# A change to a kernel

A Trainium2 kernel in raw Bass. Each change is traced through the code before it is run; then its result is given, and at the end why.

## The inputs

The reference program's inputs, by name, type and shape:

~~~text
x: float32 [3327, 256]
adj: float32 [3327, 3327]
L0_gnn_W1: float32 [64, 256]
L0_gnn_W2: float32 [64, 64]
L0_gnn_W3: float32 [64, 256]
L0_gnn_U1: float32 [2, 256, 256]
L0_gnn_U2: float32 [2, 256, 256]
L0_gnn_ln_g: float32 [256]
L0_gnn_ln_b: float32 [256]
L0_ffn_gamma: float32 [256]
L0_ffn_beta: float32 [256]
L0_ffn_Wr: float32 [256, 8]
L0_ffn_br: float32 [8]
L0_ffn_W1: float32 [8, 256, 512]
L0_ffn_b1: float32 [8, 512]
L0_ffn_W2: float32 [8, 512, 256]
L0_ffn_b2: float32 [8, 256]
~~~

## The kernel

This version passes the check below. Parts that the changes do not touch are left out, as marked.

~~~python
import concourse.bass as bass
from concourse import mybir
from contextlib import ExitStack
F32 = mybir.dt.float32
I32 = mybir.dt.int32
ALU = mybir.AluOpType
AX = mybir.AxisListType
ACT = mybir.ActivationFunctionType
P = 128
N = 3327
T = -(-N // P)
NP = T * P
LAST = N - (T - 1) * P
D = 256
DK = D // P
DA = 64
TOP_P = 0.9
EPS = 1e-5
CH = 512
CHUNKS = [(c, min(CH, NP - c)) for c in range(0, NP, CH)]
G8 = 8
NC8 = T * G8
WIN0 = 32
WIN = 64
HALVINGS = 3
AIM = 0.3 * WIN
TOP = 16.5
LN16 = 2.772588722239781
MAGIC = 12582912.0
HALF = T // 2
GROUPS = [(g, min(4, T - g)) for g in range(0, T, 4)]
E8 = 8
HID = 512
HC = HID // P
def run_turns(eng, turn):
# ... lines 36 to 40 left out
    for k in range(T - 2, T + 2):
        turn(k, k % 2)
def there(i):
    return not isinstance(i, int) or 0 <= i < T
def reach(eng, semaphore, value):
    if not isinstance(value, int) or value > 0:
        eng.wait_ge(semaphore, value)
def build(nc, a, out):
    ctx = ExitStack()
    with ctx:
        gnn = ctx.enter_context(ExitStack())
        def sb(name, shape, dt=F32):
            return gnn.enter_context(nc.sbuf_tensor(name, shape, dt))
        def sb2(name, shape, dt=F32):
            return ctx.enter_context(nc.sbuf_tensor(name, shape, dt))
        def pb(name, cols=512):
            return ctx.enter_context(nc.psum_tensor(name, [P, cols], F32))
        def sem(name):
            return ctx.enter_context(nc.semaphore(name))
        h_dram = nc.dram_tensor("h_dram", (P, T, D), F32, kind="Internal").ap()
        X0 = sb("X0", [P, T, D + 1])
        Xf1 = sb("Xf1", [P, T, D + 1])
        Xa1 = sb("Xa1", [P, T, D])
        QK = sb("QK", [P, NP])
# ... lines 65 to 85 left out
        wq_ps, wq_ok, xn_ok, xt_ps, xt_ok, qk_ps, qk_ok, c1 = (sem(n) for n in (
            "wq_ps", "wq_ok", "xn_ok", "xt_ps", "xt_ok", "qk_ps", "qk_ok", "c1"))
        xall = Xf1[:, :, 0:D]
        with nc.Block() as block:
            @block.sync
            def _(sp):
                sp.dma_start(xall, a["x"].rearrange("(t p) d -> p t d", p=P)).then_inc(x_in, 16)
                sp.dma_start(W1[:, :], a["W1"]).then_inc(w_in, 16)
                sp.dma_start(W2T[:, :], a["W2T"]).then_inc(w_in, 16)
                sp.dma_start(WqkT[:, :, 0:DA], a["W3T"].rearrange("(k p) n -> p k n", p=P)).then_inc(w_in, 16)
                sp.dma_start(U1T[:, :, :, :], a["U1T"].rearrange("s (k p) n -> p s k n", p=P)).then_inc(w_in, 16)
                sp.dma_start(U2T[:, :, :, :], a["U2T"].rearrange("s (k p) n -> p s k n", p=P)).then_inc(w_in, 16)
                sp.wait_ge(w_in, 80)
            @block.gpsimd
            def _(pool):
                pool.memset(ident[:, :], 0.0).then_inc(id0, 1)
                pool.wait_ge(id0, 1)
                pool.affine_select(out=ident[:, :], in_=ident[:, :], compare_op=ALU.not_equal, fill=1.0,
                                   base=0, pattern=[[-1, P]], channel_multiplier=1).then_inc(id1, 1)
            @block.vector
            def _(dve):
                dve.memset(X0[:, :, D:D + 1], 1.0)
                dve.wait_ge(x_in, 16)
                for t in range(T):
                    last = dve.bn_stats(stat[:, t, :], xall[:, t, :])
                last.then_inc(c1, 1)
                dve.wait_ge(c1, 1)
                for t in range(T):
                    last = dve.bn_aggr(mv[:, t, :], stat[:, t, :])
                last.then_inc(c1, 1)
                dve.wait_ge(c1, 2)
                dve.tensor_scalar(rstd[:, :], mv[:, :, 1], EPS, None, ALU.add).then_inc(st_ok, 1)
                dve.wait_ge(sq_ok, 1)
                dve.reciprocal(rstd[:, :], rstd[:, :]).then_inc(c1, 1)
                dve.wait_ge(wq_ps, 1)
                dve.tensor_copy(WqkT[:, :, DA:P], psM[:, 0:P].rearrange("p (k n) -> p k n", k=DK)).then_inc(wq_ok, 1)
                dve.wait_ge(c1, 3)
                for t in range(T):
                    dve.tensor_scalar(X0[:, t, 0:D], xall[:, t, :], mv[:, t, 0:1], rstd[:, t:t + 1],
                                      ALU.subtract, ALU.mult).then_inc(xn_ok, 1)
                dve.wait_ge(xn_ok, T)
                dve.memset(Xf1[:, :, D:D + 1], 1.0)
            @block.scalar
            def _(act):
                act.wait_ge(st_ok, 1)
                act.activation(rstd[:, :], rstd[:, :], ACT.Sqrt).then_inc(sq_ok, 1)
                for t in range(T):
                    act.wait_ge(xt_ps, t + 1)
                    if t >= 1:
                        act.wait_ge(qk_ps, t)
                    act.copy(xT[:, 0:DK, :], psT[t % 2][:, 0:D].rearrange("p (k n) -> p k n", k=DK)).then_inc(xt_ok, 1)
                    act.wait_ge(qk_ps, t + 1)
                    act.copy(QK[:, t * P:(t + 1) * P], psL[t % 2][:, 0:P]).then_inc(qk_ok, 1)
            @block.tensor
            def _(pe):
                pe.wait_ge(w_in, 80)
                for k in range(DK):
                    last = pe.matmul(psM[:, k * DA:(k + 1) * DA], W1[:, k * P:(k + 1) * P], W2T[:, :],
                                     start=True, stop=True)
                last.then_inc(wq_ps, 1)
                pe.wait_ge(id1, 1)
                pe.wait_ge(wq_ok, 1)
                for t in range(T):
                    pe.wait_ge(xn_ok, t + 1)
                    if t >= 2:
                        pe.wait_ge(xt_ok, t - 1)
                    for k in range(DK):
                        last = pe.transpose(psT[t % 2][:, k * P:(k + 1) * P], X0[:, t, k * P:(k + 1) * P], ident[:, :])
                    last.then_inc(xt_ps, 1)
                    pe.wait_ge(xt_ok, t + 1)
                    if t >= 2:
                        pe.wait_ge(qk_ok, t - 1)
                    for k in range(DK):
                        last = pe.matmul(psL[t % 2][:, 0:P], WqkT[:, k, :], xT[:, k, :], start=(k == 0), stop=(k == DK - 1))
                    last.then_inc(qk_ps, 1)
        L = sb("L", [P, NP])
        E = sb("E", [P, 2, NP])
        M = sb("M", [P, NP])
        adj = sb("adj", [P, 2, HALF, P])
        AT = sb("AT", [P, 2, 4, P])
        CL = sb("CL", [P, 2, NC8])
        CE = sb("CE", [P, 2, NC8])
        U = sb("U", [P, WIN])
# ... lines 169 to 172 left out
        S = sb("S", [P, 2])
        st = sb("st", [P, 4])
        new = sb("new", [P, 4])
        und = sb("und", [P, 4], I32)
        hiF = sb("hiF", [P, 2])
        tF = sb("tF", [P, 2])
        loF = sb("loF", [P, 2])
        sm = sb("sm", [P, 16])
        gei = sb("gei", [P, 2], I32)
        fl = sb("fl", [P, 32])
        flT = sb("flT", [P, 32])
        fr = sb("fr", [P, 1])
        fg = sb("fg", [1, 4])
        open_i = sb("open_i", [1, 1], I32)
        sinv = sb("sinv", [P, 2])
        rinv = sb("rinv", [P, 1])
        hx = sb("hx", [P, 2, D])
        def step(s):
            Xf, Xa = (X0, X0) if s == 0 else (Xf1, Xa1)
            qk = QK if s == 0 else QKn
            adj_in = [sem(f"adj_in{h}_{s}") for h in range(2)]
            hx_in = [sem(f"hx_in{h}_{s}") for h in range(2)]
            (adj_used, qw_ok, lg_ps, lg_ev, cl_ok, e_ok, a_ok, t_ps,
             t_ev, at_used, xw_ok, xt_ps, xt_ok, z_ps, h_ok, h_out, ce_ok, ch, g_ok, pch, probe_ok, probed, probed0, s_ok) = (
                sem(f"{name}_{s}") for name in (
                    "adj_used", "qw_ok", "lg_ps", "lg_ev", "cl_ok", "e_ok", "a_ok", "t_ps",
                    "t_ev", "at_used", "xw_ok", "xt_ps", "xt_ok", "z_ps", "h_ok", "h_out", "ce_ok", "ch", "g_ok", "pch", "probe_ok", "probed", "probed0", "s_ok"))
            NCH = len(CHUNKS)
            NG = len(GROUPS)
            with nc.Block() as block:
                @block.sync
                def _(sp):
                    for h in range(2):
                        sp.dma_start(adj[:, h, :, :], a["adjT"][0, :, h * HALF:(h + 1) * HALF, :]).then_inc(adj_in[h], 16)
                    with sp.Fori(1, T) as i:
                        for h in range(2):
                            free = sp.snap(i * 2 - 1 + h)
                            src = a["adjT"][bass.ds(i, 1), :, h * HALF:(h + 1) * HALF, :]
                            sp.wait_ge(adj_used, free)
                            sp.dma_start(adj[:, h, :, :], src.rearrange("a p j n -> p (a j) n")).then_inc(adj_in[h], 16)
                @block.gpsimd
                def _(pool):
                    n = [0]
                    def link(ins):
                        n[0] += 1
                        ins.then_inc(pch, 1)
                        pool.wait_ge(pch, n[0])
                    q = lambda k: pm[:, k:k + 1]
                    def guess(i, p):
                        TG, LT, GE = q(0), q(1), q(2)
                        pool.sem_clear(pch)
                        n[0] = 0
                        pool.wait_ge(s_ok, 1)
                        pool.sem_clear(s_ok)
                        pool.tensor_scalar(TG, SG[:, 0:1], TOP_P, None, ALU.mult)
                        pool.tensor_scalar(loG[:, 1:2], SG[:, 0:1], 0.95, None, ALU.mult)
                        pool.memset(tb[:, 0:1], TOP)
                        pool.memset(hiG[:, 1:2], 0.0)
                        link(pool.tensor_scalar(q(3), SG[:, 0:1], (1 - TOP_P) * 0.9 / NP, None, ALU.mult))
                        pool.tensor_copy(hiG[:, 0:1], tb[:, 0:1].bitcast(I32))
                        link(pool.tensor_copy(loG[:, 0:1], q(3).bitcast(I32)))
                        for r in range(HALVINGS):
                            link(pool.tensor_tensor(q(3), hiG[:, 0:1], loG[:, 0:1], ALU.add))
                            pool.tensor_scalar(tG[:, 0:1], q(3), 0.5, None, ALU.mult)
                            link(pool.tensor_scalar(tb[:, 0:1].bitcast(I32), q(3), 0.5, None, ALU.mult))
                            pool.tensor_scalar(ntb[:, 0:1], tb[:, 0:1], -1.0, None, ALU.mult).then_inc(probe_ok, 1)
                            pool.wait_ge(probed0, 1)
                            pool.sem_clear(probed0)
                            pool.wait_ge(probed, 1)
                            pool.sem_clear(probed)
                            link(pool.tensor_scalar(q(4), pr[:, 1:2], float(N), 0.5, ALU.add, ALU.mult))
                            link(pool.tensor_tensor(q(4), q(4), tb[:, 0:1], ALU.mult))
                            link(pool.tensor_tensor(tG[:, 1:2], q(4), pr[:, 0:1], ALU.add))
                            pool.tensor_scalar(LT, tG[:, 1:2], TG, None, ALU.is_lt)
                            pool.tensor_scalar(GE, tG[:, 1:2], TG, None, ALU.is_ge)
                            pool.tensor_tensor(dG[:, 0:2], tG[:, :], loG[:, :], ALU.subtract)
                            link(pool.tensor_tensor(dG[:, 2:4], tG[:, :], hiG[:, :], ALU.subtract))
                            pool.tensor_scalar(dG[:, 0:2], dG[:, 0:2], GE, None, ALU.mult)
                            link(pool.tensor_scalar(dG[:, 2:4], dG[:, 2:4], LT, None, ALU.mult))
                            pool.tensor_tensor(loG[:, :], loG[:, :], dG[:, 0:2], ALU.add)
                            link(pool.tensor_tensor(hiG[:, :], hiG[:, :], dG[:, 2:4], ALU.add))
                        link(pool.tensor_copy(tb[:, 0:1].bitcast(I32), hiG[:, 0:1]))
                        pool.tensor_tensor(q(5), loG[:, 1:2], hiG[:, 1:2], ALU.subtract)
                        pool.tensor_tensor(q(6), loG[:, 0:1], hiG[:, 0:1], ALU.subtract)
                        pool.tensor_tensor(q(4), TG, hiG[:, 1:2], ALU.subtract)
                        link(pool.tensor_scalar(q(3), tb[:, 0:1], AIM, None, ALU.mult))
                        pool.memset(q(7), -1.0)
                        pool.tensor_scalar(q(5), q(5), 1e-9, None, ALU.max)
                        link(pool.tensor_tensor(q(4), q(4), q(3), ALU.subtract))
                        link(pool.tensor_tensor(q(5), q(5), q(7), ALU.pow))
                        link(pool.tensor_tensor(q(4), q(4), q(5), ALU.mult))
                        link(pool.tensor_scalar(q(4), q(4), 0.0, 0.98, ALU.max, ALU.min))
                        link(pool.tensor_tensor(q(4), q(4), q(6), ALU.mult))
                        link(pool.tensor_tensor(q(4), q(4), hiG[:, 0:1], ALU.add))
                        pool.tensor_copy(aimed[:, p:p + 1].bitcast(I32), q(4)).then_inc(g_ok, 1)
                    def put(i, p):
                        dst = h_dram[:, bass.ds(i, 1), :]
                        pool.wait_ge(h_ok, i + 1)
                        pool.dma_start(dst, hb[:, p:p + 1, :]).then_inc(h_out, 16)
                    if s == 0:
                        with pool.Fori(0, T // 2) as m:
                            put(m * 2, 0)
                            put(m * 2 + 1, 1)
                    else:
                        for p in range(2):
                            pool.dma_start(hx[:, p:p + 1, :], h_dram[:, p:p + 1, :]).then_inc(hx_in[p], 16)
                        guess(0, 0)
                        guess(1, 1)
                        guess(2, 0)
                        with pool.Fori(0, T // 2 - 2) as m:
                            for p in range(2):
                                put(m * 2 + p, p)
                                pool.dma_start(hx[:, p:p + 1, :], h_dram[:, bass.ds(m * 2 + 2 + p, 1), :]).then_inc(hx_in[p], 16)
                                guess(m * 2 + 3 + p, 1 - p)
                        put(T - 4, 0)
                        pool.dma_start(hx[:, 0:1, :], h_dram[:, T - 2:T - 1, :]).then_inc(hx_in[0], 16)
                        guess(T - 1, 1)
                        put(T - 3, 1)
                        pool.dma_start(hx[:, 1:2, :], h_dram[:, T - 1:T, :]).then_inc(hx_in[1], 16)
                        put(T - 2, 0)
                        put(T - 1, 1)
                    pool.wait_ge(h_out, 16 * T)
                @block.tensor
                def _(pe):
                    def turned(i, p, g):
                        g0, n = GROUPS[g]
                        reach(pe, t_ev, i * NG + g - 1)
                        for y in range(n):
                            last = pe.transpose(psT[(p * NG + g) % 2][:, y * P:(y + 1) * P],
                                                E[:, p, (g0 + y) * P:(g0 + y + 1) * P], ident[:, :])
                        last.then_inc(t_ps, 1)
                    def attend(i, p, between):
                        pe.wait_ge(a_ok, i + 1)
                        turned(i, p, 0)
                        for g, (g0, n) in enumerate(GROUPS):
                            if g + 1 < NG:
                                turned(i, p, g + 1)
                            if g == 1:
                                between()
                            pe.wait_ge(t_ev, i * NG + g + 1)
                            if g == 0:
                                reach(pe, xw_ok, i)
                            for y in range(n):
                                jt = g0 + y
                                last = pe.matmul(psA[:, 0:D], AT[:, (p * NG + g) % 2, y, :], Xa[:, jt, 0:D],
                                                 start=(jt == 0), stop=(jt == T - 1))
                            last.then_inc(at_used, 1)
                    def post_turn(i, p):
                        pe.wait_ge(xw_ok, i + 1)
                        reach(pe, h_ok, i)
                        for y in range(4):
                            last = pe.transpose(psM[:, y * P:(y + 1) * P], xw[:, p, y // 2, (y % 2) * P:(y % 2 + 1) * P],
                                                ident[:, :])
                        last.then_inc(xt_ps, 1)
                    def post_products(i):
                        pe.wait_ge(xt_ok, i + 1)
                        for y in range(4):
                            w = U1T if y < 2 else U2T
                            last = pe.matmul(psM[:, 0:D], xT[:, y, :], w[:, s, y % 2, :], start=(y == 0), stop=(y == 3))
                        if s == 0:
                            for k in range(DK):
                                last = pe.matmul(psM[:, D:D + P], WqkT[:, k, :], xT[:, 2 + k, :], start=(k == 0), stop=(k == 1))
                        last.then_inc(z_ps, 1)
                    def diffuse(i, p):
                        reach(pe, xw_ok, i - 1)
                        for h in range(2):
                            pe.wait_ge(adj_in[h], i * 16 + 16)
# ... lines 340 to 344 left out
                    def logits(i, p):
                        pe.wait_ge(qw_ok, i + 1)
                        for c, (c0, w) in enumerate(CHUNKS):
                            reach(pe, lg_ev, i * NCH + c - 1)
                            pe.matmul(psL[(p * NCH + c) % 2][:, 0:w], qw[:, p, :], qk[0:DA, c0:c0 + w],
                                      start=True, stop=True).then_inc(lg_ps, 1)
                    def turn(k, p):
                        if there(k - 2):
                            post_turn(k - 2, p)
                        if there(k - 1):
                            attend(k - 1, 1 - p, lambda: post_products(k - 2) if there(k - 2) else None)
                        elif there(k - 2):
                            post_products(k - 2)
                        if there(k):
                            diffuse(k, p)
                        if there(k + 2):
                            logits(k + 2, p)
                    run_turns(pe, turn)
                @block.scalar
                def _(act):
                    def candidates(i, p):
                        act.wait_ge(cl_ok, i + 1)
                        act.activation(CE[:, p, :], CL[:, p, :], ACT.Exp, bias=nm[:, p:p + 1]).then_inc(ce_ok, 1)
                    def exponentials(i, p):
                        act.wait_ge(cl_ok, i + 1)
                        reach(act, t_ps, (i - 1) * NG)
                        act.activation(E[:, p, 0:N], L[:, 0:N], ACT.Exp, bias=nm[:, p:p + 1],
                                       accum_out=S[:, p:p + 1]).then_inc(e_ok, 1)
                    def probe(i, p):
                        act.wait_ge(e_ok, i + 1)
                        act.copy(SG[:, 0:1], S[:, p:p + 1]).then_inc(s_ok, 1)
                        for r in range(HALVINGS):
                            act.wait_ge(probe_ok, i * HALVINGS + r + 1)
                            act.activation(QK[:, 0:N], E[:, p, 0:N], ACT.Relu, bias=ntb[:, 0:1],
                                           accum_out=pr[:, 0:1]).then_inc(probed0, 1)
                            act.activation(X0[:, :, :].rearrange("p t d -> p (t d)")[:, 0:N], E[:, p, 0:N], ACT.Sign, bias=ntb[:, 0:1],
                                           accum_out=pr[:, 1:2]).then_inc(probed, 1)
                    def take_logits(i, p):
                        act.copy(qw[:, p, :], qk[DA:P, bass.ds(i * P, P)]).then_inc(qw_ok, 1)
                        if there(i - 1):
                            act.wait_ge(e_ok, i)
                        for c, (c0, w) in enumerate(CHUNKS):
                            act.wait_ge(lg_ps, i * NCH + c + 1)
                            act.copy(L[:, c0:c0 + w], psL[(p * NCH + c) % 2][:, 0:w]).then_inc(lg_ev, 1)
                    def take_turned(i, p, g):
                        g0, n = GROUPS[g]
                        gb = (p * NG + g) % 2
                        act.wait_ge(t_ps, i * NG + g + 1)
                        reach(act, at_used, i * NG + g - 1)
                        act.copy(AT[:, gb, 0:n, :], psT[gb][:, 0:n * P].rearrange("p (y n) -> p y n", y=n)).then_inc(t_ev, 1)
                    def take_rows(i):
                        act.wait_ge(xt_ps, i + 1)
                        reach(act, z_ps, i)
                        act.copy(xT[:, :, :], psM[:, :].rearrange("p (y n) -> p y n", y=4)).then_inc(xt_ok, 1)
                    def turn(k, p):
                        if there(k - 2):
                            take_rows(k - 2)
                        if there(k - 1):
                            for g in range(NG):
                                take_turned(k - 1, 1 - p, g)
                        if there(k + 1):
                            if s == 0:
                                candidates(k + 1, 1 - p)
                            exponentials(k + 1, 1 - p)
                            if s == 1:
                                probe(k + 1, 1 - p)
                        if there(k + 2):
                            take_logits(k + 2, p)
                    run_turns(act, turn)
                @block.vector
                def _(dve):
                    n = [0]
                    def link(ins):
                        n[0] += 1
                        ins.then_inc(ch, 1)
                        dve.wait_ge(ch, n[0])
                    def fresh():
                        dve.sem_clear(ch)
                        n[0] = 0
                    c = lambda k: sm[:, k:k + 1]
                    def largest(i, p):
                        fresh()
                        dve.wait_ge(lg_ev, (i + 1) * NCH)
                        link(dve.memset(c(15), 0.0))
                        if s == 0:
                            for t in range(T):
                                w = P if t < T - 1 else LAST
                                last = dve.max(CL[:, p, t * G8:(t + 1) * G8], L[:, t * P:t * P + w])
                            link(last)
                            link(dve.tensor_reduce(c(15), CL[:, p, :], AX.X, ALU.max))
                        else:
                            link(dve.tensor_reduce(c(15), L[:, 0:N], AX.X, ALU.max))
                        dve.tensor_scalar(nm[:, p:p + 1], c(15), -1.0, LN16, ALU.mult, ALU.add).then_inc(cl_ok, 1)
                    def window(C, W, TT, Fh):
                        link(dve.tensor_reduce(c(1), C[:, G8 - 1:NC8:G8], AX.X, ALU.max))
                        for r in range(W // G8):
                            link(dve.max(U[:, r * G8:(r + 1) * G8], C))
                            if r < W // G8 - 1:
                                link(dve.match_replace(C, U[:, r * G8:(r + 1) * G8], C, 0.0))
                        link(dve.tensor_tensor_scan(cum[:, 0:W], ones[:, 0:W], U[:, 0:W], Fh, ALU.mult, ALU.add))
                        link(dve.scalar_tensor_tensor(wv[:, 0:W], cum[:, 0:W], TT, U[:, 0:W], ALU.is_ge, ALU.mult))
                        dve.tensor_reduce(c(2), wv[:, 0:W], AX.X, ALU.max)
                        link(dve.tensor_tensor(c(3), U[:, W - 1:W], c(1), ALU.max))
                        dve.tensor_tensor(new[:, 3:4], c(2), c(3), ALU.is_le)
                        link(dve.tensor_tensor(new[:, 0:1], c(2), c(3), ALU.max))
                        link(dve.scalar_tensor_tensor(wv[:, 0:W], U[:, 0:W], new[:, 0:1], U[:, 0:W], ALU.is_gt, ALU.mult,
                                                      accum_out=c(4)))
                        link(dve.scalar_tensor_tensor(wv[:, 0:W], U[:, 0:W], new[:, 0:1], U[:, 0:W], ALU.is_ge, ALU.mult,
                                                      accum_out=c(5)))
                        link(dve.tensor_scalar(new[:, 1:3], sm[:, 4:6], Fh, None, ALU.add))
# ... lines 455 to 462 left out
                    def still():
                        return dve.value_load(open_i[0:1, 0:1])
# ... lines 465 to 492 left out
                    def select(i, p):
                        TT = c(0)
# ... lines 495 to 504 left out
                        else:
                            dve.wait_ge(g_ok, i + 1)
                            dve.tensor_copy(tF[:, 0:1], aimed[:, p:p + 1])
                            dve.memset(hiF[:, 0:1], TOP)
# ... lines 509 to 514 left out
                        with dve.While(still):
                            fresh()
                            for _ in range(HALVINGS):
# ... lines 518 to 520 left out
                                link(dve.scalar_tensor_tensor(M[:, :], E[:, p, :], tF[:, 0:1], E[:, p, :],
                                                              ALU.is_ge, ALU.mult, accum_out=tF[:, 1:2]))
                                bracket(TT)
                            link(dve.scalar_tensor_tensor(c(6), hiF[:, 0:1], -AIM, TT, ALU.mult, ALU.add))
                            dve.tensor_tensor(c(7), loF[:, 1:2], hiF[:, 1:2], ALU.subtract)
                            link(dve.tensor_tensor(c(6), c(6), hiF[:, 1:2], ALU.subtract))
                            link(dve.tensor_scalar(c(7), c(7), 1e-9, None, ALU.max))
                            link(dve.reciprocal(c(7), c(7)))
                            link(dve.tensor_tensor(c(6), c(6), c(7), ALU.mult))
                            link(dve.tensor_scalar(c(6), c(6), 0.0, 0.98, ALU.max, ALU.min))
                            link(dve.tensor_copy(c(8), hiF[:, 0:1].bitcast(I32)))
                            link(dve.scalar_tensor_tensor(c(7), loF[:, 0:1].bitcast(I32), 1.0, c(8), ALU.mult, ALU.subtract))
                            dve.tensor_tensor(c(9), c(6), c(7), ALU.mult)
                            link(dve.tensor_scalar(c(7), c(7), -512.0, None, ALU.is_ge))
                            link(dve.scalar_tensor_tensor(geo[:, 0:1], c(6), 0.0, c(7), ALU.is_le, ALU.max))
                            link(dve.tensor_tensor(tF[:, 0:1].bitcast(I32), c(8), c(9), ALU.add))
                            link(dve.copy_predicated(tF[:, 0:1], geo[:, 0:1], hiF[:, 0:1]))
                            below(p, TT)
                            any_row(st[:, 3:4])
                        fresh()
                    def keep(i, p):
                        TT, v, Fg, Fe = c(0), st[:, 0:1], st[:, 1:2], st[:, 2:3]
                        dve.tensor_tensor(c(2), Fe, Fg, ALU.subtract)
                        dve.tensor_tensor(c(3), TT, Fg, ALU.subtract)
                        link(dve.reciprocal(c(1), v))
                        link(dve.tensor_scalar(sm[:, 2:4], sm[:, 2:4], c(1), None, ALU.mult))
                        dve.tensor_scalar(c(10), c(2), MAGIC, -MAGIC, ALU.add, ALU.add)
                        link(dve.tensor_scalar(c(4), c(3), MAGIC, -MAGIC, ALU.add, ALU.add))
                        dve.tensor_scalar(c(10), c(10), 1.0, None, ALU.max)
                        link(dve.tensor_tensor(c(5), c(3), c(4), ALU.is_gt))
                        link(dve.tensor_tensor(c(4), c(4), c(5), ALU.add))
                        link(dve.scalar_tensor_tensor(c(4), c(4), 1.0, c(10), ALU.max, ALU.min))
                        dve.tensor_tensor(c(5), c(10), c(4), ALU.subtract)
                        link(dve.scalar_tensor_tensor(c(8), c(4), v, Fg, ALU.mult, ALU.add))
                        link(dve.scalar_tensor_tensor(c(8), S[:, p:p + 1], 1e-12, c(8), ALU.mult, ALU.max))
                        link(dve.reciprocal(sinv[:, p:p + 1], c(8)))
                        any_row(c(5))
                        with dve.If(still()):
# ... lines 559 to 562 left out
                            link(dve.tensor_scalar(M[:, :], E[:, p, :], v, c(5), ALU.is_equal, ALU.mult))
                            link(dve.scalar_tensor_tensor(E[:, p, :], E[:, p, :], v, E[:, p, :], ALU.is_ge, ALU.mult))
                            dve.tensor_tensor(E[:, p, :], E[:, p, :], M[:, :], ALU.subtract).then_inc(a_ok, 1)
                        with dve.Else():
                            dve.scalar_tensor_tensor(E[:, p, :], E[:, p, :], v, E[:, p, :],
                                                     ALU.is_ge, ALU.mult).then_inc(a_ok, 1)
                        fresh()
                    def rows(i, p):
                        dve.wait_ge(adj_used, i * 2 + 2)
                        link(dve.tensor_scalar(rinv[:, :], psR[p][:, D:D + 1], 1.0, None, ALU.add))
                        link(dve.reciprocal(rinv[:, :], rinv[:, :]))
                        link(dve.tensor_tensor(xw[:, p, 0, :], psR[p][:, 0:D],
                                               Xf[:, bass.ds(i, 1), 0:D].rearrange("p a d -> p (a d)"), ALU.add))
                        link(dve.tensor_scalar(xw[:, p, 0, :], xw[:, p, 0, :], rinv[:, :], None, ALU.mult))
                        dve.wait_ge(at_used, i * NG + NG)
                        dve.tensor_scalar(xw[:, p, 1, :], psA[:, 0:D], sinv[:, p:p + 1], None, ALU.mult).then_inc(xw_ok, 1)
                        if s == 0:
                            dve.wait_ge(xw_ok, i + 1)
                            dve.tensor_copy(Xf1[:, bass.ds(i, 1), 0:D], xw[:, p, 0:1, :])
                            dve.tensor_copy(Xa1[:, bass.ds(i, 1), :], xw[:, p, 1:2, :])
                    def sums(i, p):
                        if s == 0:
                            prev = X0[:, bass.ds(i, 1), 0:D].rearrange("p a d -> p (a d)")
                        else:
                            dve.wait_ge(hx_in[p], (i - p) * 8 + 16)
                            prev = hx[:, p, :]
                        reach(dve, h_out, i * 16)
                        dve.wait_ge(z_ps, i + 1)
                        if s == 0:
                            dve.tensor_copy(QKn[:, bass.ds(i * P, P)], psM[:, D:D + P])
                        dve.tensor_tensor(hb[:, p, :], psM[:, 0:D], prev, ALU.add).then_inc(h_ok, 1)
                    def turn(k, p):
                        if there(k + 1):
                            largest(k + 1, 1 - p)
                        if there(k):
                            select(k, p)
                            keep(k, p)
                        if there(k - 1):
                            rows(k - 1, 1 - p)
                        if there(k - 2):
                            sums(k - 2, p)
                    dve.memset(zer[:, :], 0.0)
                    dve.memset(ones[:, :], 1.0)
                    dve.memset(fl[:, :], 0.0)
                    link(dve.memset(E[:, :, N:NP], 0.0))
                    run_turns(dve, turn)
        zer = sb("zer", [P, 1])
        geo = sb("geo", [P, 2], I32)
        tS = sb("tS", [P, 2])
        pm = sb("pm", [P, 8])
        tb = sb("tb", [P, 1])
        loG = sb("loG", [P, 2])
        hiG = sb("hiG", [P, 2])
        tG = sb("tG", [P, 2])
        dG = sb("dG", [P, 4])
        SG = sb("SG", [P, 1])
        ntb = sb("ntb", [P, 1])
        pr = sb("pr", [P, 2])
        aimed = sb("aimed", [P, 2])
        step(0)
        step(1)
        gnn.close()
        xr = sb2("xr", [P, T, D])
        xn = sb2("xn", [P, T, D])
        xnT = sb2("xnT", [P, DK, NP])
        W1e = sb2("W1e", [P, DK, E8, HID])
        W2e = sb2("W2e", [P, HC, E8, D])
        b1T = sb2("b1T", [P, E8, HC])
        b2s = sb2("b2s", [E8, D])
        vec = sb2("vec", [P, 4, D])
        wr = sb2("wr", [P, DK, E8])
        brs = sb2("brs", [P, E8])
        idn = sb2("idn", [P, P])
        stat2 = sb2("stat2", [P, T, 6])
        mv2 = sb2("mv2", [P, T, 2])
        r1 = sb2("r1", [P, T])
        r2 = sb2("r2", [P, T])
        rl = sb2("rl", [P, T, E8])
# ... lines 641 to 646 left out
        with nc.Block() as block:
            @block.sync
            def _(sp):
                sp.dma_start(xn[:, :, :], h_dram).then_inc(f_h, 16)
                sp.dma_start(xr[:, :, :], a["x"].rearrange("(t p) d -> p t d", p=P)).then_inc(f_x, 16)
                sp.dma_start(vec[:, :, :], a["vec"]).then_inc(f_v, 16)
                sp.dma_start(wr[:, :, :], a["Wr"].rearrange("(k p) e -> p k e", p=P)).then_inc(f_v, 16)
                sp.dma_start(brs[:, :], a["br"]).then_inc(f_v, 16)
                sp.dma_start(b2s[:, :], a["b2"]).then_inc(f_v, 16)
                sp.dma_start(b1T[:, :, :], a["b1T"]).then_inc(f_v, 16)
                sp.dma_start(W1e[:, :, :, :], a["W1e"]).then_inc(f_w, 16)
                sp.dma_start(W2e[:, :, :, :], a["W2e"]).then_inc(f_w, 16)
                sp.wait_ge(f_w, 32)
            @block.gpsimd
            def _(pool):
                pool.memset(idn[:, :], 0.0).then_inc(i0, 1)
                pool.wait_ge(i0, 1)
                pool.affine_select(out=idn[:, :], in_=idn[:, :], compare_op=ALU.not_equal, fill=1.0,
                                   base=0, pattern=[[-1, P]], channel_multiplier=1).then_inc(i1, 1)
            @block.vector
            def _(dve):
                n = [0]
                q = [0]
                def link(ins):
                    n[0] += 1
                    ins.then_inc(f_c, 1)
                    dve.wait_ge(f_c, n[0])
                def over_tiles(k):
                    return vec[:, k:k + 1, :].to_broadcast([P, T, D])
                def moments(src):
                    for t in range(T):
                        last = dve.bn_stats(stat2[:, t, :], src[:, t, :])
                    link(last)
                    for t in range(T):
                        last = dve.bn_aggr(mv2[:, t, :], stat2[:, t, :])
                    link(last)
                def rsqrt(r, var):
                    q[0] += 1
                    dve.tensor_scalar(r[:, :], var, EPS, None, ALU.add).then_inc(f_sq, 1)
                    dve.wait_ge(f_sqd, q[0])
                    link(dve.reciprocal(r[:, :], r[:, :]))
                def centre(dst, src, r):
                    for t in range(T):
                        last = dve.tensor_scalar(dst[:, t, :], src[:, t, :], mv2[:, t, 0:1], r[:, t:t + 1],
                                                 ALU.subtract, ALU.mult)
                    link(last)
                dve.wait_ge(f_h, 16)
# ... lines 694 to 708 left out
                link(dve.tensor_tensor(xn[:, :, :], xn[:, :, :], over_tiles(2), ALU.mult))
                dve.tensor_tensor(xn[:, :, :], xn[:, :, :], over_tiles(3), ALU.add).then_inc(f_xn, 1)
                dve.wait_ge(f_rp, 1)
                link(dve.tensor_tensor(rl[:, :, :], banks[4][:, 0:T * E8].rearrange("p (t e) -> p t e", e=E8),
# ... lines 713 to 716 left out
                link(dve.tensor_tensor(wf[:, :, :], rl[:, :, :], top[:, :, 0:1].to_broadcast([P, T, E8]), ALU.subtract))
                dve.tensor_tensor(rl[:, :, :], rl[:, :, :], top[:, :, 1:2].to_broadcast([P, T, E8]), ALU.is_ge).then_inc(f_rl, 1)
                dve.wait_ge(f_rl, 1)
                dve.wait_ge(f_ex, 1)
# ... lines 721 to 725 left out
                for t in range(T):
                    dve.wait_ge(f_bp, t + 1)
                    dve.tensor_tensor(xr[:, t, :], banks[6 + t % 2][:, 0:D], xr[:, t, :], ALU.add).then_inc(f_be, 1)
                dve.wait_ge(f_be, T)
            @block.scalar
            def _(act):
                for k, r in enumerate((r1, r1, r2)):
                    act.wait_ge(f_sq, k + 1)
                    act.activation(r[:, :], r[:, :], ACT.Sqrt).then_inc(f_sqd, 1)
                for g in range(T // 2):
                    act.wait_ge(f_tp, g + 1)
                    act.copy(xnT[:, :, g * 2 * P:(g + 1) * 2 * P],
                             banks[g % 4][:, :].rearrange("p (k n) -> p k n", k=DK)).then_inc(f_te, 1)
                act.wait_ge(f_rl, 1)
                act.activation(wf[:, :, :], wf[:, :, :], ACT.Exp).then_inc(f_ex, 1)
                for t in range(T):
                    act.wait_ge(f_wtp, t + 1)
                    act.copy(wT[:, t, :], banks[5][0:E8, (t % 4) * P:(t % 4 + 1) * P]).then_inc(f_wte, 1)
            @block.tensor
            def _(pe):
                pe.wait_ge(i1, 1)
                pe.wait_ge(f_xn, 1)
                for g in range(T // 2):
                    if g >= 4:
                        pe.wait_ge(f_te, g - 3)
                    for k in range(DK):
                        for u in range(2):
                            last = pe.transpose(banks[g % 4][:, (k * 2 + u) * P:(k * 2 + u + 1) * P],
                                                xn[:, 2 * g + u, k * P:(k + 1) * P], idn[:, :])
                    last.then_inc(f_tp, 1)
                for t in range(T):
                    pe.wait_ge(f_te, t // 2 + 1)
                    for k in range(DK):
                        last = pe.matmul(banks[4][:, t * E8:(t + 1) * E8], xnT[:, k, t * P:(t + 1) * P], wr[:, k, :],
                                         start=(k == 0), stop=(k == DK - 1))
                last.then_inc(f_rp, 1)
                pe.wait_ge(f_wf, 1)
                for t in range(T):
                    if t >= 4:
                        pe.wait_ge(f_wte, t - 3)
                    pe.transpose(banks[5][0:E8, (t % 4) * P:(t % 4 + 1) * P], wf[:, t, :], idn[:, :]).then_inc(f_wtp, 1)
                    pe.wait_ge(f_wte, t + 1)
                    if t >= 2:
                        pe.wait_ge(f_be, t - 1)
                    pe.matmul(banks[6 + t % 2][:, 0:D], wT[:, t, :], b2s[:, :], start=True, stop=True).then_inc(f_bp, 1)
        G = sb2("G", [P, 2, HC, 2 * P])
# ... lines 772 to 774 left out
        (h_psd, g_ok, y_psd, y_ok, ob_ok, o_done0, xc) = (sem(f"g_{k}") for k in range(7))
        NB = T // 2
        with nc.Block() as block:
            @block.tensor
            def _(pe):
                def up(m, e):
                    k8 = m * E8 + e
                    if not (isinstance(m, int) and e < 2):
                        pe.wait_ge(g_ok, k8 - 1)
                    for c in range(HC):
                        for k in range(DK):
                            last = pe.matmul(banks[2 * (e % 2) + c // 2][:, (c % 2) * 2 * P:(c % 2 + 1) * 2 * P],
                                             W1e[:, k, e, c * P:(c + 1) * P], xnT[:, k, bass.ds(m * 2 * P, 2 * P)],
                                             start=(k == 0), stop=(k == DK - 1))
                    last.then_inc(h_psd, 1)
                def down(m, e):
                    k8 = m * E8 + e
                    pe.wait_ge(g_ok, k8 + 1)
                    if not (isinstance(m, int) and e < 2):
                        pe.wait_ge(y_ok, k8 - 1)
                    for u in range(2):
                        for c in range(HC):
                            last = pe.matmul(banks[4 + e % 2][:, u * D:(u + 1) * D], G[:, e % 2, c, u * P:(u + 1) * P],
                                             W2e[:, c, e, :], start=(c == 0), stop=(c == HC - 1))
                    last.then_inc(y_psd, 1)
                def pair(m):
                    up(m, 0)
                    for e in range(E8):
                        if e + 1 < E8:
                            up(m, e + 1)
                        down(m, e)
                pair(0)
                with pe.Fori(1, NB) as m:
                    pair(m)
            @block.scalar
            def _(act):
                def pair(m):
                    for e in range(E8):
                        k8 = m * E8 + e
                        act.wait_ge(h_psd, k8 + 1)
                        if not (isinstance(m, int) and e < 2):
                            act.wait_ge(y_psd, k8 - 1)
                        for c in range(HC):
                            last = act.activation(G[:, e % 2, c, :], banks[2 * (e % 2) + c // 2][:, (c % 2) * 2 * P:(c % 2 + 1) * 2 * P],
                                                  ACT.Gelu, bias=b1T[:, e, c:c + 1])
                        last.then_inc(g_ok, 1)
                pair(0)
                with act.Fori(1, NB) as m:
                    pair(m)
            @block.vector
            def _(dve):
                ws = wfs
                def pair(m):
                    dve.tensor_copy(ws[:, :, :], wf[:, bass.ds(m * 2, 2), :])
                    dve.tensor_copy(acc[:, :, :], xr[:, bass.ds(m * 2, 2), :]).then_inc(xc, 1)
                    dve.wait_ge(xc, m + 1)
                    for e in range(E8):
                        k8 = m * E8 + e
                        dve.wait_ge(y_psd, k8 + 1)
                        for u in range(2):
                            dst = acc[:, u, :]
                            last = dve.scalar_tensor_tensor(dst, banks[4 + e % 2][:, u * D:(u + 1) * D], ws[:, u, e:e + 1],
                                                            acc[:, u, :], ALU.mult, ALU.add)
                            if e < E8 - 1 and u == 1:
                                last.then_inc(y_ok, 1)
                        if e < E8 - 1:
                            dve.wait_ge(y_ok, k8 + 1)
                    last.then_inc(y_ok, 1)
                    dve.wait_ge(y_ok, m * E8 + E8)
                    if not (isinstance(m, int)):
                        dve.wait_ge(o_done0, m * 16)
                    dve.tensor_copy(ob[:, 0, :, :], acc[:, :, :]).then_inc(ob_ok, 1)
                    dve.wait_ge(ob_ok, m + 1)
                pair(0)
                with dve.Fori(1, NB) as m:
                    pair(m)
            @block.sync
            def _(sp):
                with sp.Fori(0, NB - 1) as m:
                    r0 = sp.snap(m * 2 * P)
                    sp.wait_ge(ob_ok, m + 1)
                    sp.dma_start(out[bass.ds(r0, 2 * P), :].rearrange("(u p) d -> p u d", u=2), ob[:, 0, :, :]).then_inc(o_done0, 16)
                sp.wait_ge(ob_ok, NB)
                sp.dma_start(out[(NB - 1) * 2 * P:(NB - 1) * 2 * P + P, :], ob[:, 0, 0, :]).then_inc(o_done0, 16)
                sp.dma_start(out[(NB - 1) * 2 * P + P:N, :], ob[0:LAST, 0, 1, :]).then_inc(o_done0, 16)
                sp.wait_ge(o_done0, 16 * (NB + 1))
_OUT = ((N, D), "float32")
def kernel(**inputs):
# ... lines 863 to 888 left out
    for k, v in lay.items():
        v = np.ascontiguousarray(v)
        arrays[f"in_{k}"] = v
        aps[k] = nc.dram_tensor(f"in_{k}", v.shape, _mybir.dt.from_np(v.dtype), kind="ExternalInput").ap()
    o = nc.dram_tensor("out_0", _OUT[0], _mybir.dt.from_np(np.dtype(_OUT[1])), kind="ExternalOutput").ap()
# ... lines 894 to 897 left out
~~~

## The check

Each version is built for the chip and then run in the instruction-level simulator with its race detector on. The run must end, and the outputs must be finite and agree with the reference within bounds. A version can fail by a data race, a semaphore race, a deadlock, NaN or inf, wrong values, a read of memory that it has not written, or a refusal by the build. The simulator fills memory that was never written with NaN and refuses most reads of bytes that still belong to an earlier tile.

## Change 1, to the kernel above

~~~diff
--- before.py
+++ after.py
@@ -193,10 +193,10 @@
             adj_in = [sem(f"adj_in{h}_{s}") for h in range(2)]
             hx_in = [sem(f"hx_in{h}_{s}") for h in range(2)]
             (adj_used, qw_ok, lg_ps, lg_ev, cl_ok, e_ok, a_ok, t_ps,
-             t_ev, at_used, xw_ok, xt_ps, xt_ok, z_ps, h_ok, h_out, ce_ok, ch, g_ok, pch, probe_ok, probed, probed0, s_ok) = (
+             t_ev, at_used, xw_ok, xt_ps, xt_ok, z_ps, h_ok, h_out, ce_ok, ch, g_ok, pch, probe_ok, probed, probed0, s_ok, last_ok, lasted) = (
                 sem(f"{name}_{s}") for name in (
                     "adj_used", "qw_ok", "lg_ps", "lg_ev", "cl_ok", "e_ok", "a_ok", "t_ps",
-                    "t_ev", "at_used", "xw_ok", "xt_ps", "xt_ok", "z_ps", "h_ok", "h_out", "ce_ok", "ch", "g_ok", "pch", "probe_ok", "probed", "probed0", "s_ok"))
+                    "t_ev", "at_used", "xw_ok", "xt_ps", "xt_ok", "z_ps", "h_ok", "h_out", "ce_ok", "ch", "g_ok", "pch", "probe_ok", "probed", "probed0", "s_ok", "last_ok", "lasted"))
             NCH = len(CHUNKS)
             NG = len(GROUPS)
             with nc.Block() as block:
@@ -219,38 +219,52 @@
                         pool.wait_ge(pch, n[0])
                     q = lambda k: pm[:, k:k + 1]
                     def guess(i, p):
-                        TG, LT, GE = q(0), q(1), q(2)
+                        TG, LT, GE, B, W = q(0), q(1), q(2), q(8), q(9)
                         pool.sem_clear(pch)
                         n[0] = 0
                         pool.wait_ge(s_ok, 1)
                         pool.sem_clear(s_ok)
                         pool.tensor_scalar(TG, SG[:, 0:1], TOP_P, None, ALU.mult)
+                        pool.tensor_scalar(B, SG[:, 0:1], 1 - TOP_P, None, ALU.mult)
                         pool.tensor_scalar(loG[:, 1:2], SG[:, 0:1], 0.95, None, ALU.mult)
                         pool.memset(tb[:, 0:1], TOP)
                         pool.memset(hiG[:, 1:2], 0.0)
                         link(pool.tensor_scalar(q(3), SG[:, 0:1], (1 - TOP_P) * 0.9 / NP, None, ALU.mult))
                         pool.tensor_copy(hiG[:, 0:1], tb[:, 0:1].bitcast(I32))
                         link(pool.tensor_copy(loG[:, 0:1], q(3).bitcast(I32)))
+                        link(pool.tensor_tensor(q(3), hiG[:, 0:1], loG[:, 0:1], ALU.add))
+                        pool.tensor_scalar(tG[:, 0:1], q(3), 0.5, None, ALU.mult)
+                        pool.tensor_scalar(tb[:, 0:1].bitcast(I32), q(3), 0.5, None, ALU.mult).then_inc(probe_ok, 1)
+                        link(pool.tensor_tensor(W, loG[:, 0:1], hiG[:, 0:1], ALU.subtract))
                         for r in range(HALVINGS):
-                            link(pool.tensor_tensor(q(3), hiG[:, 0:1], loG[:, 0:1], ALU.add))
-                            pool.tensor_scalar(tG[:, 0:1], q(3), 0.5, None, ALU.mult)
-                            link(pool.tensor_scalar(tb[:, 0:1].bitcast(I32), q(3), 0.5, None, ALU.mult))
-                            pool.tensor_scalar(ntb[:, 0:1], tb[:, 0:1], -1.0, None, ALU.mult).then_inc(probe_ok, 1)
-                            pool.wait_ge(probed0, 1)
-                            pool.sem_clear(probed0)
-                            pool.wait_ge(probed, 1)
-                            pool.sem_clear(probed)
-                            link(pool.tensor_scalar(q(4), pr[:, 1:2], float(N), 0.5, ALU.add, ALU.mult))
-                            link(pool.tensor_tensor(q(4), q(4), tb[:, 0:1], ALU.mult))
-                            link(pool.tensor_tensor(tG[:, 1:2], q(4), pr[:, 0:1], ALU.add))
-                            pool.tensor_scalar(LT, tG[:, 1:2], TG, None, ALU.is_lt)
-                            pool.tensor_scalar(GE, tG[:, 1:2], TG, None, ALU.is_ge)
+                            mass = tG[:, 1:2]
+                            if r < HALVINGS - 1:
+                                link(pool.tensor_scalar(W, W, 0.5, None, ALU.mult))
+                                link(pool.tensor_scalar(q(6), W, -0.5, tG[:, 0:1], ALU.mult, ALU.add))
+                                pool.wait_ge(probed0, 1)
+                                pool.sem_clear(probed0)
+                                pool.wait_ge(probed, 1)
+                                pool.sem_clear(probed)
+                                link(pool.tensor_scalar(q(4), pr[:, 1:2], float(N), 0.5, ALU.add, ALU.mult))
+                                link(pool.tensor_scalar(q(4), q(4), tb[:, 0:1], pr[:, 0:1], ALU.mult, ALU.subtract))
+                                link(pool.tensor_scalar(q(5), q(4), B, W, ALU.is_gt, ALU.mult))
+                                pool.tensor_scalar(tb[:, 0:1].bitcast(I32), q(5), q(6), None,
+                                                   ALU.add).then_inc(probe_ok if r < HALVINGS - 2 else last_ok, 1)
+                                link(pool.tensor_tensor(mass, SG[:, 0:1], q(4), ALU.subtract))
+                            else:
+                                pool.wait_ge(lasted, 1)
+                                pool.sem_clear(lasted)
+                                link(pool.tensor_copy(mass, m3[:, 0:1]))
+                            pool.tensor_scalar(LT, mass, TG, None, ALU.is_lt)
+                            pool.tensor_scalar(GE, mass, TG, None, ALU.is_ge)
                             pool.tensor_tensor(dG[:, 0:2], tG[:, :], loG[:, :], ALU.subtract)
                             link(pool.tensor_tensor(dG[:, 2:4], tG[:, :], hiG[:, :], ALU.subtract))
                             pool.tensor_scalar(dG[:, 0:2], dG[:, 0:2], GE, None, ALU.mult)
                             link(pool.tensor_scalar(dG[:, 2:4], dG[:, 2:4], LT, None, ALU.mult))
                             pool.tensor_tensor(loG[:, :], loG[:, :], dG[:, 0:2], ALU.add)
                             link(pool.tensor_tensor(hiG[:, :], hiG[:, :], dG[:, 2:4], ALU.add))
+                            if r < HALVINGS - 1:
+                                link(pool.tensor_tensor(tG[:, 0:1], q(5), q(6), ALU.add))
                         link(pool.tensor_copy(tb[:, 0:1].bitcast(I32), hiG[:, 0:1]))
                         pool.tensor_tensor(q(5), loG[:, 1:2], hiG[:, 1:2], ALU.subtract)
                         pool.tensor_tensor(q(6), loG[:, 0:1], hiG[:, 0:1], ALU.subtract)
@@ -281,16 +295,14 @@
                         guess(2, 0)
                         with pool.Fori(0, T // 2 - 2) as m:
                             for p in range(2):
+                                guess(m * 2 + 3 + p, 1 - p)
                                 put(m * 2 + p, p)
                                 pool.dma_start(hx[:, p:p + 1, :], h_dram[:, bass.ds(m * 2 + 2 + p, 1), :]).then_inc(hx_in[p], 16)
-                                guess(m * 2 + 3 + p, 1 - p)
-                        put(T - 4, 0)
-                        pool.dma_start(hx[:, 0:1, :], h_dram[:, T - 2:T - 1, :]).then_inc(hx_in[0], 16)
                         guess(T - 1, 1)
-                        put(T - 3, 1)
-                        pool.dma_start(hx[:, 1:2, :], h_dram[:, T - 1:T, :]).then_inc(hx_in[1], 16)
-                        put(T - 2, 0)
-                        put(T - 1, 1)
+                        for i in range(T - 4, T):
+                            put(i, i % 2)
+                            if i + 2 < T:
+                                pool.dma_start(hx[:, i % 2:i % 2 + 1, :], h_dram[:, i + 2:i + 3, :]).then_inc(hx_in[i % 2], 16)
                     pool.wait_ge(h_out, 16 * T)
                 @block.tensor
                 def _(pe):
@@ -372,12 +384,13 @@
                                        accum_out=S[:, p:p + 1]).then_inc(e_ok, 1)
                     def probe(i, p):
                         act.wait_ge(e_ok, i + 1)
+                        reach(act, g_ok, i)
                         act.copy(SG[:, 0:1], S[:, p:p + 1]).then_inc(s_ok, 1)
-                        for r in range(HALVINGS):
-                            act.wait_ge(probe_ok, i * HALVINGS + r + 1)
-                            act.activation(QK[:, 0:N], E[:, p, 0:N], ACT.Relu, bias=ntb[:, 0:1],
+                        for r in range(HALVINGS - 1):
+                            act.wait_ge(probe_ok, i * (HALVINGS - 1) + r + 1)
+                            act.activation(QK[:, 0:N], E[:, p, 0:N], ACT.Relu, bias=tb[:, 0:1], scale=-1.0,
                                            accum_out=pr[:, 0:1]).then_inc(probed0, 1)
-                            act.activation(X0[:, :, :].rearrange("p t d -> p (t d)")[:, 0:N], E[:, p, 0:N], ACT.Sign, bias=ntb[:, 0:1],
+                            act.activation(X0[:, :, :].rearrange("p t d -> p (t d)")[:, 0:N], E[:, p, 0:N], ACT.Sign, bias=tb[:, 0:1], scale=-1.0,
                                            accum_out=pr[:, 1:2]).then_inc(probed, 1)
                     def take_logits(i, p):
                         act.copy(qw[:, p, :], qk[DA:P, bass.ds(i * P, P)]).then_inc(qw_ok, 1)
@@ -591,6 +604,11 @@
                         if s == 0:
                             dve.tensor_copy(QKn[:, bass.ds(i * P, P)], psM[:, D:D + P])
                         dve.tensor_tensor(hb[:, p, :], psM[:, 0:D], prev, ALU.add).then_inc(h_ok, 1)
+                    def last_probe(i, p):
+                        dve.wait_ge(last_ok, i + 1)
+                        link(dve.memset(c(14), 0.0))
+                        dve.scalar_tensor_tensor(M[:, :], E[:, p, :], tb[:, 0:1], E[:, p, :],
+                                                 ALU.is_ge, ALU.mult, accum_out=m3[:, 0:1]).then_inc(lasted, 1)
                     def turn(k, p):
                         if there(k + 1):
                             largest(k + 1, 1 - p)
@@ -601,6 +619,8 @@
                             rows(k - 1, 1 - p)
                         if there(k - 2):
                             sums(k - 2, p)
+                        if s == 1 and there(k + 1):
+                            last_probe(k + 1, 1 - p)
                     dve.memset(zer[:, :], 0.0)
                     dve.memset(ones[:, :], 1.0)
                     dve.memset(fl[:, :], 0.0)
@@ -609,14 +629,14 @@
         zer = sb("zer", [P, 1])
         geo = sb("geo", [P, 2], I32)
         tS = sb("tS", [P, 2])
-        pm = sb("pm", [P, 8])
+        pm = sb("pm", [P, 10])
         tb = sb("tb", [P, 1])
         loG = sb("loG", [P, 2])
         hiG = sb("hiG", [P, 2])
         tG = sb("tG", [P, 2])
         dG = sb("dG", [P, 4])
         SG = sb("SG", [P, 1])
-        ntb = sb("ntb", [P, 1])
+        m3 = sb("m3", [P, 1])
         pr = sb("pr", [P, 2])
         aimed = sb("aimed", [P, 2])
         step(0)
~~~

### Trace

1. Hunks in diff order.
 - Two semaphores per step, `last_ok` and `lasted`.
 - `guess` adds `B=q(8)` and `W=q(9)`. It sends the first threshold before the loop and the next one inside rounds 0 and 1, and round 2 takes its mass from `m3`.
 - Pool order in step 1: `guess` now comes before `put` and the `hx` load, and the tail is rewritten.
 - `probe`: a new wait on `g_ok`, two rounds instead of three, and bias `tb` with scale -1 instead of `ntb`.
 - New `last_probe` on Vector, writing `c(14)`, `M` and `m3`, called at the end of `turn`.
 - `pm` goes from 8 to 10 columns, and `ntb` becomes `m3`.

2. Names and space. `q(9)` needs `pm` of width 10, which it has. `m3` is [P,1] and is allocated before `step(0)` runs. `ntb` has no remaining use in the printed code. The growth is 8 bytes per partition plus any padding; hidden allocations prevent a total. Four more semaphores leave the printed count below the 256 on the core, of which some are reserved.

3. Operands. `tensor_scalar(q(4), q(4), tb, pr[:,0:1], ...)`, `(q(5), q(4), B, W, ...)` and `(q(6), W, -0.5, tG[:,0:1], ...)` use [P,1] float32 scalars or immediates, all in SBUF, so Pool touches no PSUM. In the `tensor_scalar` calls of `guess` the int32 view appears only as an output, as before. ACT computes func(scale*in+bias), as the Trainium skill's ScalarE page says, so Relu gives max(tb-E,0) and Sign gives sign(tb-E).

4. Arithmetic. The count is (sum sign + 3327)/2, the elements below tb. Then `q(4)` = count*tb - sum relu is the mass below tb. `q(4) > B`, with B=0.1*S, means the mass above is under 0.9*S, so the search must move down.
 With W0=lo-hi negative, round 0 has W=W0/2 and q(6)=mid+|W0|/4. If the comparison holds, q(5)=W and the next point is mid-|W0|/4; otherwise it is mid+|W0|/4. Round 1 uses W0/4 and q(6)=t+|W0|/8. Both are the right bisection points.
 Can `q(4)>B` and `mass<TG` disagree by rounding? Yes, near a tie, but the result only seeds `aimed`. `select` starts with `hiF=TOP` and refines in `While(still)`; part of it is hidden, but the printed loop measures its own masses.

5. Pool hazards inside a guess. `tG[:,0:1]` and `tb` are written, then `link(W ...)` waits on a later instruction that uses the same partitions. Each core works through its own share in order, so that wait covers these earlier writes too, and `q(6)` sees `tG`.
 In round 0 the new `tb` is written after the waits on `probed0` and `probed` and after the linked reads of `tb` and `pr`. `mass` is linked before LT and GE. `tG[:,0:1]` changes only after the linked updates of loG and hiG. `q(5)` and `q(6)` survive until that write. Round 2 links the copy from `m3`. No stale operand remains.

6. Counts on `probe_ok`. Each guess gives one before the loop and one in round 0 (`r < HALVINGS - 2`, 0<1); round 1 gives `last_ok`. ACT waits for i*2+1 and i*2+2: 1,2 for i=0; 27,28 for i=13; 51,52 for i=25. Vector waits on `last_ok` for 1, 14 and 26. All match.

7. Clears. `probed` rises for round 1 only after the second `probe_ok`, which follows the clear. `lasted` rises only after `last_ok`, and the next one belongs to a later guess, past the clear. Can ACT raise `s_ok` or overwrite `SG` while guess(i-1) still reads `SG` for `mass`? `reach(act, g_ok, i)` demands i finished guesses, and `g_ok` is the final instruction of each. That also protects `pr`.

8. Vector data. Who orders `E[:,p]` before `last_probe(i)` reads it? ACT waits `e_ok` at i+1, runs the probes, Pool waits `probed`, then writes `tb` and raises `last_ok`: a full chain. The overwrite by exponentials(i+2) waits cl_ok i+3, from Vector turn i+1. `select(i)` at turn i has already waited `g_ok` i+1, which follows `lasted`. Column N of E is zeroed; tb is positive, so it adds nothing.

9. `M` and the chain count. keep(k) may end with an unlinked read of `M`, followed in the same turn by last_probe(k+1) writing `M`. The `link(dve.memset(c(14), 0.0))` waits for a later instruction on the same strict FIFO engine, and at turn 1 and later the four links of `rows` do so too. A subsequent `M` write in `select` waits `g_ok`, past `lasted`. The count after keep's `fresh()` is 0, then 4 after rows, 5 after the new link; at k=-1 it continues from largest's count. The next `largest` clears after that wait. `c(14)` has no printed reader.

10. Could the new blocking on Vector form a cycle? Vector turn k: largest(k+1), select(k), keep(k), rows(k-1), sums(k-2), last_probe(k+1). The last needs ACT probe(k+1), in ACT turn k, after take_rows(k-2) and take_turned(k-1). Those need xw_ok from rows(k-2) and a_ok from keep(k-1), both in Vector turn k-1, and PE turn k work. PE post_turn(k-2) needs h_ok from sums(k-3), also turn k-1. exponentials(k+1) needs largest(k+1), earlier in this turn. `g_ok` k+1 needs last_probe(k), turn k-1. Nothing points forward.

11. Pool reorder against sums. sums(i) waits h_out 16*i, so it needs put(i-1), which sits after guess(i+2). That guess needs last_probe(i+2) at Vector turn i+1, while sums(i) runs at turn i+2.
 - First: sums(0) uses the initial hx load. sums(1) at turn 3 needs put(0), after guess(3), which last_probe(3) in turn 2 closes.
 - Middle: sums(12) at turn 14 needs put(11), after guess(14), turn 13.
 - Last: the Fori over 11 trips covers guesses 3..24, puts 0..21 and loads 2..23. Then guess(25), served in turn 24, and puts 22..25 with loads 24 and 25. sums(23) at turn 25 needs put(22), available.
 Had guess stood before work that sums needs earlier, this would hang; the indices leave one turn of margin.

12. DMA reuse. Load i+2 into hx[p] follows the wait in put(i) for h_ok i+1, so sums(i) has read hx. Target values (i-p)*8+16 give 32 for i=2, matching two loads. Only one put is in flight, because the next sums waits for its full 16. The write of row i to `h_dram` follows the load of row i through hx_in and h_ok.

13. `aimed[:,p]` is rewritten by guess(i+2), whose end needs last_probe(i+2) in turn i+1, after select(i) read it. Step 0 never calls `last_probe`, `probe` or `guess`, so its new semaphores lie idle.

14. Partly left out: `run_turns`, `select`, `below`, `bracket`, `any_row`, `keep`, `diffuse`; the printed calls suffice for the order used above. The riskiest new access is `last_probe` writing `M` and reading `tb` beside Pool and the previous keep. It is closed by `dve.wait_ge(last_ok, i + 1)`, the link on `c(14)` and Pool's wait on `lasted`. No fault was found, so the forecast is that the version passes.

Verdict before the run: it passes the check (chance of passing: 86 in 100).

### Result

The version passed the check.

## Why change 1 passed

A near version failed with a data race:

~~~text
RaceCondition: Single-core race (core 0)
WRITE(SG) without proper synchronization with prior op READ(SG) which is Pool instruction #71, but this WRITE is only synchronized with Pool instructions through #70.
Prior Instruction I-4146 :  PL TensorTensor out=[dt.float32@tG_set+1:[[2, 128], [1, 1]]] in=[dt.float32@SG_set:[[1, 128], [1, 1]], dt.float32@pm_set+4:[[10, 128], [1, 1]]] op=AluOpType.subtract  update:S[pch_1]++1
Current Instruction I-5698 : ACT TensorCopy wait:S[e_ok_1]>=2 out=[dt.float32@SG_set:[[1, 128], [1, 1]]] in=[dt.float32@S_set+1:[[2, 128], [1, 1]]]  update:S[s_ok_1]++1
~~~

From that version to this one:

~~~diff
--- before.py
+++ after.py
@@ -385,4 +385,5 @@
                     def probe(i, p):
                         act.wait_ge(e_ok, i + 1)
+                        reach(act, g_ok, i)
                         act.copy(SG[:, 0:1], S[:, p:p + 1]).then_inc(s_ok, 1)
                         for r in range(HALVINGS - 1):
~~~

The easiest place to break is `SG`. The kernel before the change reads it only at the start of `guess`, before any `probe_ok` of that guess, and ACT waits for all of those before its next `act.copy(SG[:, 0:1], ...)`. The change adds `mass = SG - q(4)` in rounds 0 and 1. The round 1 read comes after `last_ok`, so ACT's `probe_ok` waits, 1 and 2 for row 0, no longer cover it.

The near version lacks `reach(act, g_ok, i)`. Its message names the pair: Pool #71 reads `SG` and `pm_set+4`, which is `q(4)`, and writes `tG_set+1`. ACT's copy takes `S_set+1`, row 1, after `e_ok_1` >= 2. Order through #70 is what the code gives: the `tb` write raises `last_ok`, `last_probe(0)` waits for it, `largest(1)` follows on Vector and raises `cl_ok`, and `exponentials(1)` raises `e_ok`. The read comes one instruction later.

With the added line ACT needs `g_ok` >= 1 before row 1. `g_ok` rises on the last instruction of `guess(0)`, after `link` has waited for the `SG` read. The deciding rule comes from the code and the message: a compute instruction's increment covers its own instruction and that engine's earlier compute, never a later read. The wait makes no cycle, since `last_probe(k)` runs in Vector turn k-1, before ACT needs it.

The trace in hindsight. The forecast was right. Step 7 decided it: it asked whether ACT can "overwrite `SG` while guess(i-1) still reads `SG` for `mass`" and closed that with `reach(act, g_ok, i)`, the exact line the near version lacks. Step 10 showed that this wait and the new Vector wait point only backwards, and step 11's turn counts hold on recount for T = 26. Step 14 named `last_probe` as the riskiest access, while the run shows that of the near version to be `SG`. The pass settles the doubts on `M`, `tb`, the clears and the Pool reorder for the simulator; the chip was not run. Steps 8 to 10 lean partly on `select`, `keep` and `run_turns`, of which lines are left out.

To carry over. When a change adds a later read of a single-buffered tile such as `SG`, check that the next writer on another engine waits, directly or through other engines' waits, on an increment of that read or of a later compute instruction or drain of the reading engine, because waits that covered the earlier reads may end one instruction too soon.
